# A change to a kernel

A Trainium2 kernel in raw Bass. Each change is traced through the code before it is run; then its result is given, and at the end why.

## The inputs

From the reference program:

~~~python
kernel_name = 'mk_decoder_preln_d2_seqx_r8_a92c1d'
~~~

The reference program's inputs, by name, type and shape:

~~~text
x: float32 [8, 256, 128]
ctx_2048: float32 [8, 256, 256]
mask_BxS2_fk1: float32 [8, 256]
mask_BxS2_ik0: int32 [8, 256]
L0_attn_Wq: float32 [128, 64]
L0_attn_Wk: float32 [128, 64]
L0_attn_Wv: float32 [128, 128]
L0_attn_Wg: float32 [128, 128]
L0_attn_Wgk1: float32 [128, 16]
L0_attn_Wgk2: float32 [16, 64]
L0_attn_bgk2: float32 [64]
L0_attn_norm_w: float32 [16]
L0_attn_Wo: float32 [128, 128]
L0_xattn_W_src: float32 [256, 256]
L0_xattn_b_src: float32 [256]
L0_xattn_W_tgt: float32 [128, 128]
L0_xattn_b_tgt: float32 [128]
L0_xattn_W_out: float32 [128, 256]
L0_xattn_b_out: float32 [128]
L0_ffn_router_w: float32 [128, 8]
L0_ffn_router_b: float32 [8]
L0_ffn_w1: float32 [8, 128, 1024]
L0_ffn_w2: float32 [8, 512, 128]
L1_attn_W_DQ: float32 [128, 32]
L1_attn_W_UQ: float32 [32, 128]
L1_attn_W_QR: float32 [32, 64]
L1_attn_W_DKV: float32 [128, 32]
L1_attn_W_UK: float32 [32, 128]
L1_attn_W_UV: float32 [32, 128]
L1_attn_W_KR: float32 [128, 4]
L1_attn_W_O: float32 [128, 128]
L1_xattn_b: float32 [1]
L1_ffn_w_gate: float32 [128, 8]
L1_ffn_b_gate: float32 [8]
L1_ffn_W1: float32 [8, 128, 512]
L1_ffn_b1: float32 [8, 512]
L1_ffn_W2: float32 [8, 512, 128]
L1_ffn_b2: float32 [8, 128]
~~~

## The kernel

This version passes the check below. Parts that the changes do not touch are left out, as marked.

~~~python
import numpy as np
import concourse.bass as bass
from concourse import mybir
from contextlib import ExitStack
FP32 = mybir.dt.float32
BF16 = mybir.dt.bfloat16
I32 = mybir.dt.int32
U32 = mybir.dt.uint32
ALU = mybir.AluOpType
ACT = mybir.ActivationFunctionType
AX = mybir.AxisListType
B, T, D, DC = 8, 256, 128, 256
P = 128
TILES = B * T // P
QT = 4
QN = QT * P
QUADS = TILES // QT
QB = QN // T
CHUNK = 64
GH, DK, DV = 8, 8, 16
XH, XD = 8, 16
STRIP = 32
# ... lines 23 to 25 left out
MH, MD, MR, ML = 16, 8, 4, 32
MG = MH // 4
# ... lines 28 to 32 left out
CLIP = 80.0
X_COLS, M_COLS = D + XH, D + MH
L0_PERIOD, L1_PERIOD = 57.0, 72.0
GLA_STRETCH = 1.35
def alternate(*programs):
    waiting = [[next(p), k, p] for k, p in enumerate(programs)]
# ... lines 39 to 44 left out
CONST_PLAN = [("ident", 128), ("chunk_mask", 128), ("tri", 128), ("ones", 128), ("head_mask", 8),
# ... lines 46 to 48 left out
              ("clip_mask", 3 * 128), ("lat_rope", 256), ("q_rope", 256), ("m_sel", MG * M_COLS), ("sel_rope", MG * 128)]
WEIGHT_PLAN = [("wq", 128), ("wk", 128), ("wv", 128), ("wg", 128), ("wgk1", 128), ("wgk2", 128), ("bgk", 1),
# ... lines 51 to 53 left out
               ("m_k", MG * 128), ("m_v", 128), ("m_o", 128), ("x1_b", 1), ("r1_w", EXP), ("r1_b", EXP),
# ... lines 55 to 64 left out
def build(nc, A):
    ctx = ExitStack()
    with ctx:
        def sb(name, shape, dt=FP32):
            return ctx.enter_context(nc.sbuf_tensor(name, shape, dt))
        sems = {}
        def S(name):
            if name not in sems:
                sems[name] = ctx.enter_context(nc.semaphore(name))
            return sems[name]
# ... lines 75 to 79 left out
        def W(name, rows=P, r0=0):
            a, n = WC[name]
            return wts[r0:r0 + rows, a:a + n]
# ... lines 83 to 90 left out
        def flat(t):
            return t.rearrange("p a b -> p (a b)")
# ... lines 93 to 98 left out
        ka = sb("ka", [P, MG, QN])
        vm = sb("vm", [P, QT, MH, STRIP])
        am = sb("am", [P, 2, GH, P])
        gate = sb("gate", [P, QT, D])
        ke_bd = sb("ke_bd", [P, QT, P])
        kdn = sb("kdn", [P, QT, P])
        qe_bd = sb("qe_bd", [P, 2, GH, CHUNK])
        gla_own = sb("gla_own", [P, 2 * QN])
        qe = gla_own[:, 0:QT * CHUNK].rearrange("p (j t) -> p j t", j=QT)
        st = gla_own[:, QT * CHUNK:QT * CHUNK + 3 * QB * D].rearrange("p (c b d) -> p c b d", c=3, b=QB)
        ss = sb("ss", [P, QT * GH])
        rs = sb("rs", [P, QT * GH])
        lr, absz, negz, cum = w2_part[0:4]
        go = w2_part[4:6]
        o_sb = w2_part[6].rearrange("p (a d) -> p a d", a=QT)
        g_oT = w2_part[7]
        vx = vm[:, :, 0:XH, :]
        eb, enb, ke, kd = (qa[:, g, :] for g in range(MG))
        sq = kd.rearrange("p (a d) -> p a d", a=QT)
        ctxT = sb("ctxT", [P, 2, QN])
        mask_row = sb("mask_row", [P, B * T])
        mask_bias = sb("mask_bias", [4, B * T])
        mask_col = sb("mask_col", [P, TILES])
        has = sb("has", [P, B])
        nothas = sb("nothas", [P, B])
        mask_i = mask_row[:, :].bitcast(I32)
        qs = sb("qs", [P, XG, QN])
        xn_pad = sb("xn_pad", [P, QT, XG, 4, STRIP])
        neg_max = sb("neg_max", [P, QT, XH])
        nm_rows = sb("nm_rows", [XH, QN])
        on = (sb("on0", [P, QN])[:, :], sb("on1", [P, QN])[:, :])
        x_out = sb("x_out", [P, QT, D])
        x_oT = sb("x_oT", [P, QN])
        rden = sb("rden", [P, QT, XH])
        m_rden = sb("m_rden", [P, QT, MH])
        def ks(layer, q):
            return ka[:, q % 2 * XG:(q % 2 + 1) * XG, :] if layer == 0 else ks1
        ks1 = gla_own[:, :].rearrange("p (g t) -> p g t", g=XG)
        vx1 = flat(qe_bd[:, :, :, :].rearrange("p a h i -> p a (h i)")).rearrange("p (a h d) -> p a h d", a=QT, h=XH)
        xv = (vm[:, :, XH:2 * XH, :], vx1)
        lat = flat(gate[:, :, :])
# ... lines 140 to 146 stand in the diff
        lmax = sb("lmax", [P, TILES])
        lex = sb("lex", [P, TILES, EXP])
        lsum = sb("lsum", [P, TILES])
        prob = sb("prob", [P, TILES])
        amin = sb("amin", [P, TILES])
        onehot = sb("onehot", [P, TILES, EXP])
        tie = sb("tie", [P, TILES, EXP])
        rank = sb("rank", [P, (QT + 1) * EXP])
        row_of = sb("row_of", [P, QT, EXP])
        rows_e = sb("rows_e", [P, 2, EXP])
        tiles_e = sb("tiles_e", [P, 2, EXP])
        shift_e = sb("shift_e", [P, 2, EXP])
        used_e = sb("used_e", [P, 2, EXP])
        space_e, first_e, jump_e, grown, slot_end = (
            sb(name, [P, EXP]) for name in ("space_e", "first_e", "jump_e", "grown", "slot_end"))
        opens = sb("opens", [P, QT, EXP])
        more = sb("more", [P, EXP, TILES])
        ends = sb("ends", [P, EXP])
        pos_f = sb("pos_f", [P, TILES])
        pos = sb("pos", [P, TILES], U32)
        slot_ge = sb("slot_ge", [P, SLOTS, EXP])
        slot_f = sb("slot_f", [P, SLOTS])
        slot_e = sb("slot_e", [P, SLOTS])
        turn_e = sb("turn_e", [P, SLOTS // 4], I32)
        zeros = sb("zeros", [P, 4 * D])
        hidT = pT[:, 0, :].rearrange("p (s f) -> p s f", s=2)
        xs, xsT, ys = (pT[:, 1 + k // 2, k % 2 * 512:(k % 2 + 1) * 512].rearrange("p (s d) -> p s d", s=4)
                       for k in range(3))
        act_a = am[:, 0, :, :].rearrange("p h i -> p (h i)").rearrange("p (s f) -> p s f", s=2)
        hid = am[:, 1, :, :].rearrange("p h i -> p (h i)").rearrange("p (s f) -> p s f", s=2)
        ps = ctx.enter_context(nc.psum_tensor("ps", [P, 8, 512], FP32))
        def bank(b, rows=P, r0=0):
            return ps[r0:r0 + rows, b, :]
        ident = C("ident")
        block = ctx.enter_context(nc.Block())
        def tri3(ap, k):
            return ap.rearrange("p (a b) -> p a b", a=k)
        def tiles_of(q):
            return slice(q * QT, (q + 1) * QT)
        def dve_ln_stats(v, s, n, q):
# ... lines 187 to 203 left out
        def pool_ln(g, s, n):
            g.wait_ge(S(s + "_mv"), n + 1)
            g.tensor_tensor(ve[s][:, :], mv[s][:, :, 1], C("eps")[:, 0:QT], ALU.add).then_inc(S(s + "_ve"), 1)
            g.wait_ge(S(s + "_ve"), n + 1)
            g.tensor_tensor(rstd[s][:, :], ve[s][:, :], C("neg_half")[:, 0:QT], ALU.pow).then_inc(S(s + "_rstd"), 1)
        def warm(pe, b, n):
            for _ in range(n):
                pe.matmul(bank(b), ident, cst[:, 0:QN], start=True, stop=True)
        def pe_ln(pe, s, n, q, b):
            for j in range(QT):
                pe.wait_ge(S(s + "_xn"), n * QT + j + 1)
                i = pe.transpose(bank(b)[:, j * P:(j + 1) * P], xn_all[:, q * QT + j, :], ident)
            i.then_inc(S(s + "_xnT_ps"), 1)
        def act_ln(a, s, m, b):
            a.wait_ge(S(s + "_xnT_ps"), m + 1)
            a.activation(xnT[s][:, :], bank(b), ACT.Copy).then_inc(S(s + "_xnT"), 1)
# ... lines 220 to 258 left out
        def dve_place_steps(v, n, q):
# ... lines 260 to 266 left out
            v.tensor_tensor(rows_e[:, new, :], rows0, rank[:, QT * EXP:R_COLS], ALU.add)
            v.scalar_tensor_tensor(space_e[:, :], tiles0, float(P), rows0, ALU.mult, ALU.subtract)
            sort_step(v.tensor_tensor(first_e[:, :], rows0, shift0, ALU.add))
# ... lines 270 to 273 left out
            sort_step(v.tensor_tensor(row_of[:, :, :], place, over(first_e[:, :], te, 1), ALU.add))
            yield
            sort_wait(v)
            v.tensor_reduce(tiles_e[:, new, :], more[:, :, :], AX.X, ALU.add)
# ... lines 278 to 281 left out
            v.tensor_tensor_scan(ends[:, :], C("ones")[:, 0:EXP], tiles_e[:, new, :], 0.0, ALU.mult, ALU.add)
# ... lines 283 to 286 left out
            v.tensor_tensor(jump_e[:, :], jump_e[:, :], ends[:, :], ALU.add)
            v.tensor_tensor(used_e[:, new, :], ends[:, EXP - 1:EXP].broadcast_to([P, EXP]), ends[:, :], ALU.subtract)
            sort_step(v.tensor_tensor(slot_end[:, :], used0, ends[:, :], ALU.add))
# ... lines 290 to 298 left out
            v.tensor_tensor(shift_e[:, new, :], shift0, grown[:, :], ALU.add)
            sort_step(v.tensor_tensor(row_of[:, :, :], row_of[:, :, :], opens[:, :, :], ALU.add))
            yield
            sort_wait(v)
            sort_step(v.tensor_reduce(pos_f[:, t], row_of[:, :, :], AX.X, ALU.add))
# ... lines 304 to 311 left out
            sort_step(v.tensor_reduce(slot_f[:, :], slot_ge[:, :, :], AX.X, ALU.add))
# ... lines 313 to 318 left out
            if q > 0:
                sort_step(v.tensor_tensor(slot_e[:, :], slot_e[:, :], slot_f[:, :], ALU.add))
# ... lines 321 to 328 left out
        def pe_gla(pe, q):
            at = gla_at(q)
            def scores(j, b):
                pe.wait_ge(S("qe_bd"), q * QT + j + 1)
                pe.matmul(bank(b), ke_bd[:, j, :], qe_bd[:, j % 2, :, :], start=True, stop=True)\
                  .then_inc(S("sc_ps"), 1)
            def outputs(j):
                t = j % 2
                pe.wait_ge(S("am"), 2 * (q * QT + j + 1))
                for h in range(GH):
                    i = pe.matmul(bank(5, STRIP, STRIP * (h % 4))[:, h // 4 * T + t * P:h // 4 * T + (t + 1) * P],
                                  vx[:, j, h, :], am[:, j % 2, h, :], start=True, stop=True, skip_group_check=True)
                i.then_inc(S("o_ps"), 1)
            def updates(cs):
                for c in cs:
                    for b in range(QB):
                        j, r = 2 * b + c // 2, CHUNK * (c % 2)
                        at_col = (c // 2 * QB + b) * D
                        i = pe.matmul(bank(6 + c % 2)[:, at_col:at_col + D], kdn[r:r + CHUNK, j, :],
                                      vx[r:r + CHUNK, j, :, 0:DV], start=True, stop=True)
                i.then_inc(S("u_ps"), 1)
            def to_tokens(b):
                pe.wait_ge(S("go"), QB * q + b + 1)
                for t in range(2):
                    cols = slice(t * P, (t + 1) * P)
                    for g in range(2):
                        pe.matmul(bank(7 - b)[:, cols], go[b][:, g * T + t * P:g * T + (t + 1) * P],
                                  C("x_sel")[:, g * X_COLS:g * X_COLS + D], start=(g == 0), stop=False,
                                  skip_group_check=True)
                    for c in range(max(2 * t, 1), 2 * t + 2):
                        r = CHUNK * (c % 2)
                        i = pe.matmul(bank(7 - b)[r:r + CHUNK, cols], qe[r:r + CHUNK, 2 * b + t, :],
                                      st[r:r + CHUNK, c - 1, b, :], start=False, stop=True, skip_group_check=True)
                i.then_inc(S("o_tokens"), 1)
            yield at(0)
            if q:
                pe.wait_ge(S("x_attn"), QB * q)
# ... lines 366 to 369 left out
            pe.matmul(bank(6), W("wgk1"), xnT["a"][:, :], start=True, stop=True).then_inc(S("lr_ps"), 1)
            yield at(2.5)
            for j in range(QT):
                i = pe.matmul(bank(7)[:, j * P:(j + 1) * P], xnT["a"][:, j * P:(j + 1) * P], W("wg"),
# ... lines 374 to 377 left out
            pe.matmul(bank(5), W("wgk2"), lr, start=True, stop=True).then_inc(S("z_ps"), 1)
            yield at(4.5)
            for j in range(QT):
                i = pe.matmul(bank(6)[:, j * P:(j + 1) * P], xnT["a"][:, j * P:(j + 1) * P], W("wv"),
# ... lines 382 to 385 left out
            pe.matmul(bank(5), W("wq"), xnT["a"][:, :], start=True, stop=True).then_inc(S("q_ps"), 1)
            yield at(7.6)
            pe.wait_ge(S("v_sb"), q + 1)
            pe.matmul(bank(6), W("wk"), xnT["a"][:, :], start=True, stop=True).then_inc(S("k_ps"), 1)
# ... lines 390 to 392 left out
            pe.wait_ge(S("ke_bd"), q + 1)
# ... lines 394 to 397 left out
            for j in range(QT):
                i = pe.transpose(bank(7)[:, j * P:(j + 1) * P], kd[:, j * P:(j + 1) * P], ident)
            i.then_inc(S("kdT_ps"), 1)
            yield at(16.4)
            pe.wait_ge(S("kdn"), q + 1)
# ... lines 403 to 422 left out
            to_tokens(0)
# ... lines 424 to 426 left out
            to_tokens(1)
            for b in range(QB):
                yield at(31.2 + 2.6 * b)
                pe.wait_ge(S("og"), QB * q + b + 1)
                for t in range(2):
                    i = pe.transpose(bank(5 + b)[:, t * P:(t + 1) * P], o_sb[:, 2 * b + t, :], ident)
# ... lines 433 to 435 left out
                for t in range(2):
                    j = 2 * b + t
                    i = pe.matmul(bank(7 - 2 * b)[:, t * P:(t + 1) * P], g_oT[:, j * P:(j + 1) * P], W("wo"),
                                  start=True, stop=True)
                i.then_inc(S("gla_ps"), 1)
        def act_gla(a, q):
# ... lines 442 to 446 left out
            a.activation(lr, bank(6), ACT.Copy).then_inc(S("lr_sb"), 1)
            yield at(4.3)
            a.wait_ge(S("z_ps"), q + 1)
            a.activation(absz, bank(5), ACT.Abs, bias=W("bgk")).then_inc(S("absz"), 1)
# ... lines 451 to 457 left out
            a.activation(vx[:, :, :, 0:DV], bank(6).rearrange("p (a h d) -> p a h d", a=QT, h=GH),
                         ACT.Copy).then_inc(S("v_sb"), 1)
# ... lines 460 to 465 left out
            for odd in range(2):
                r = odd * CHUNK
                i = a.activation(ke_bd[r:r + CHUNK, :, r:r + CHUNK], chunks(ke[r:r + CHUNK, :], odd), ACT.Copy)
            i.then_inc(S("ke_bd"), 1)
# ... lines 470 to 476 left out
            a.activation(kdn[:, :, :], tri3(bank(7), QT), ACT.Copy).then_inc(S("kdn"), 1)
            def copy_values(b):
                a.wait_ge(S("o_ps"), q * QT + 2 * b + 2)
                a.activation(go[b], bank(5), ACT.Copy).then_inc(S("go"), 1)
# ... lines 481 to 492 left out
            copy_values(0)
# ... lines 494 to 496 left out
            copy_values(1)
# ... lines 498 to 503 left out
            for b in range(QB):
                yield at(32.2 + 2.6 * b)
                a.wait_ge(S("goT_ps"), QB * q + b + 1)
                a.activation(g_oT[:, b * T:(b + 1) * T], bank(5 + b)[:, 0:T], ACT.Copy).then_inc(S("goT"), 1)
        def dve_gla(v, q):
# ... lines 509 to 515 left out
            v.tensor_scalar(negz, bank(5), W("bgk"), 0.0, ALU.add, ALU.min).then_inc(S("negz"), 1)
# ... lines 517 to 521 left out
            v.tensor_tensor_scan(cum, C("reset"), negz, 0.0, ALU.mult, ALU.add).then_inc(S("cum"), 1)
# ... lines 523 to 555 left out
            def carried(c):
                for b in range(QB):
                    k = b * (T // CHUNK) + c
                    i = v.scalar_tensor_tensor(st[:, c, b, :], st[:, c - 1, b, :],
                                               eb3[:, k, CHUNK - 1:CHUNK],
                                               st[:, c, b, :], ALU.mult, ALU.add)
# ... lines 562 to 580 left out
            for b in range(QB):
# ... lines 582 to 584 left out
                v.tensor_reduce(ss[:, hs], sq[:, t, :].rearrange("p a (h d) -> p (a h) d", d=DV), AX.X, ALU.add)\
# ... lines 586 to 595 left out
            for b in range(QB):
                xb = x_all[:, q * QT + 2 * b:q * QT + 2 * b + 2, :]
                yield at(33.8 + 2.6 * b)
                v.wait_ge(S("gla_ps"), QB * q + b + 1)
                v.tensor_tensor(xb, xb, bank(7 - 2 * b)[:, 0:T].rearrange("p (a d) -> p a d", a=2), ALU.add)\
                 .then_inc(S("x_attn"), 1)
        def pool_gla(g, q):
# ... lines 603 to 617 left out
            g.tensor_tensor(g4, g4, W("norm_w").unsqueeze(1).broadcast_to([P, QT * GH, DV]), ALU.mult)\
# ... lines 619 to 647 left out
        def wait_for_bank(pe, layer, q, kind, e=0):
            n = layer * QUADS + q
            at = USES[layer].index((kind, e)) - (2 if two_pairs(layer, q) else 1)
            if at < 0:
                if layer == 1:
                    pe.wait_ge(S("x_attn"), QB * (QUADS + q + 1))
# ... lines 654 to 659 left out
            elif kind == "V":
                pe.wait_ge(S("xva"), q + 1)
                pe.wait_ge(S("x_xnT"), 2 * q + 1)
            elif kind == "Q":
                pe.wait_ge(S("qf"), XG * (n + 1))
            elif kind == "M":
                pe.wait_ge(S("mx_read"), UX * n + e + 1)
            elif kind == "E":
                pe.wait_ge(S("ex_read"), UX * n + e + 1)
            elif kind == "N":
                pe.wait_ge(S("nm_rows"), QB * n + e + 1)
            elif kind == "T":
                pe.wait_ge(S("xon"), QB * n + e + 1)
            elif kind == "O":
                pe.wait_ge(S("xoT"), QB * q + e + 1)
            elif kind == "Y":
                pe.wait_ge(S("x2"), QB * n + e + 1)
            elif kind == "L":
# ... lines 678 to 680 left out
        def pe_xattn(pe, q, layer):
# ... lines 682 to 684 left out
            def strip(h):
                return h // 4, slice(STRIP * (h % 4), STRIP * (h % 4) + STRIP)
            def max_scores(e):
                b, h0 = unit(e)
                if q == QUADS - 1:
                    pe.wait_ge(S("x_attn"), QB * (layer * QUADS + QUADS))
# ... lines 691 to 695 left out
                for qt in range(2):
                    q0 = b * T + qt * P
                    for jj in range(2):
                        g, r = strip(h0 + jj)
                        i = pe.matmul(bank(use_bank(layer, "M", e, q) + jj)[:, qt * T:(qt + 1) * T], qs[r, g, q0:q0 + P],
                                      kl[r, g, b * T:(b + 1) * T], start=True, stop=True)
                i.then_inc(S("mx_ps"), 1)
            def exp_scores(e):
# ... lines 704 to 707 left out
                for kt in range(2):
                    k0 = b * T + kt * P
                    for jj in range(2):
                        g, r = strip(h0 + jj)
                        i = pe.matmul(bank(use_bank(layer, "E", e, q) + jj)[:, kt * T:(kt + 1) * T], kl[r, g, k0:k0 + P],
                                      qs[r, g, b * T:(b + 1) * T], start=True, stop=True)
                i.then_inc(S("ex_ps"), 1)
            def max_rows(b):
# ... lines 716 to 722 left out
                for t in range(2):
                    i = pe.matmul(bank(use_bank(layer, "N", b, q), XH)[:, t * P:(t + 1) * P], neg_max[:, 2 * b + t, :],
                                  ident, start=True, stop=True)
                i.then_inc(S("nm_ps"), 1)
            def values(e):
# ... lines 728 to 738 left out
                for kt in range(2):
                    for k in range(4):
                        p = pT[:, (e + 1 - k // 2) % 3, k % 2 * 512 + kt * T:k % 2 * 512 + (kt + 1) * T]
                        i = pe.matmul(bank(V_BANK[layer], STRIP, STRIP * k)[:, g * T:(g + 1) * T],
                                      xv[layer][:, 2 * b + kt, h0 + k, :], p,
                                      start=(kt == 0), stop=(kt == 1), skip_group_check=True)
                i.then_inc(S("pv"), 1)
            def to_tokens(b):
                wait_for_bank(pe, layer, q, "T", b)
                pe.wait_ge(S("xo"), QB * n + b + 1)
                for t in range(2):
                    for g in range(XG):
                        i = pe.matmul(bank(use_bank(layer, "T", b, q))[:, t * X_COLS:(t + 1) * X_COLS],
                                      on[b][:, g * T + t * P:g * T + (t + 1) * P],
                                      C("x_sel")[:, g * X_COLS:(g + 1) * X_COLS], start=(g == 0), stop=(g == XG - 1))
                i.then_inc(S("x_tokens"), 1)
            if layer == 0:
# ... lines 756 to 758 left out
                for g in range(XG):
                    for half in range(2):
                        k = (half * XG + g) * P
                        i = pe.matmul(bank(g), W("x_k")[:, k:k + P], ctxT[:, half, :],
                                      start=(half == 0), stop=(half == 1))
                    i.then_inc(S("xk_ps"), 1)
                yield at("V")
                for j in range(QT):
                    o = bank(2)[:, j * P:(j + 1) * P]
                    for half in range(2):
                        i = pe.matmul(o, ctxT[:, half, j * P:(j + 1) * P], W("x_v")[:, half * P:(half + 1) * P],
                                      start=(half == 0), stop=(half == 1))
# ... lines 771 to 776 left out
                for g in range(XG):
                    pe.matmul(bank(g), W("x_q")[:, g * P:(g + 1) * P], xnT["x"][:, :], start=True, stop=True)\
                      .then_inc(S("xq_ps"), 1)
            else:
                yield at("Q")
                wait_for_bank(pe, layer, q, "Q")
                for j in range(QT):
                    pe.wait_ge(S("x_xn"), 2 * n * QT + j + 1)
                    for g in range(XG):
                        i = pe.transpose(bank(2 + g)[:, j * P:(j + 1) * P],
                                         xn_pad[:, j, g, :, :].rearrange("p s d -> p (s d)"), ident)
# ... lines 788 to 791 left out
            for kind, e in SCORES:
# ... lines 793 to 795 left out
                elif kind == "N":
                    max_rows(e)
                elif kind == "T":
                    to_tokens(e)
# ... lines 800 to 807 left out
            if layer == 0:
                for b in range(QB):
# ... lines 810 to 812 left out
                    for t in range(2):
                        i = pe.transpose(bank(use_bank(0, "O", b))[:, t * P:(t + 1) * P], x_out[:, 2 * b + t, :], ident)
                    i.then_inc(S("xoT_ps"), 1)
                for b in range(QB):
# ... lines 817 to 819 left out
                    for t in range(2):
                        o, j = bank(use_bank(0, "Y", b))[:, t * P:(t + 1) * P], 2 * b + t
                        pe.matmul(o, xnT["x"][:, j * P:(j + 1) * P], W("x_out")[:, 0:P], start=True, stop=False)
                        i = pe.matmul(o, x_oT[:, j * P:(j + 1) * P], W("x_out")[:, P:2 * P], start=False, stop=True)
# ... lines 824 to 831 left out
            for j in range(QT):
                i = pe.matmul(bank(use_bank(layer, "R", 0, q))[:, j * EXP:(j + 1) * EXP], xnT["x"][:, j * P:(j + 1) * P],
                              W("r%d_w" % layer), start=True, stop=True)
            i.then_inc(S("lg_ps"), 1)
        def act_xattn(a, q, layer):
            n = layer * QUADS + q
            at = x_at(layer, q)
            def copy_values(b):
                a.wait_ge(S("pv"), (UX * n + UB * (b + 1)) // 2)
                a.activation(on[b], bank(V_BANK[layer]), ACT.Copy).then_inc(S("xo"), 1)
# ... lines 842 to 844 left out
            for kind, e in SCORES:
                if kind == "N":
                    yield at(kind, e, 0.5)
                    a.wait_ge(S("nm_ps"), QB * n + e + 1)
                    a.activation(nm_rows[:, e * T:(e + 1) * T], bank(use_bank(layer, "N", e, q), XH)[:, 0:T], ACT.Copy)\
                     .then_inc(S("nm_rows"), 1)
                elif kind == "E":
# ... lines 852 to 856 left out
                    out, scores = pT[:, e % 3, :].rearrange("p (a b) -> p a b", a=2), ps[:, p:p + 2, :]
                    if layer == 0:
                        i = a.activation(out, scores, ACT.Exp, scale=float(XD) ** -0.5)
                    else:
                        i = a.activation(out, scores, ACT.Exp, bias=W("x1_b"))
                    i.then_inc(S("ex_read"), 1)
                    if e == UB:
                        yield at(kind, e, 1.4)
                        copy_values(0)
                    if e == UX - 1:
                        yield at(kind, e, 2.8)
                        copy_values(1)
            if layer == 0:
                for b in range(QB):
                    yield at("O", b, 0.8)
                    a.wait_ge(S("xoT_ps"), QB * q + b + 1)
                    a.activation(x_oT[:, b * T:(b + 1) * T], bank(use_bank(0, "O", b))[:, 0:T], ACT.Copy)\
# ... lines 874 to 876 left out
        def dve_xattn(v, q, layer):
# ... lines 878 to 882 left out
            v.wait_ge(S("x_attn"), QB * (n + 1))
# ... lines 884 to 891 left out
            def keys(g):
                v.wait_ge(S("xk_ps"), XG * q + g + 1)
                v.scalar_tensor_tensor(ks(0, q)[:, g, :], bank(g), W("x_kb")[:, g:g + 1], mask_row[:, cols],
                                       ALU.add, ALU.mult).then_inc(S("kf"), 1)
# ... lines 896 to 908 left out
            for g in range(XG):
                yield at("Q", 0, 0.9 * (g + 1))
                if layer == 0:
                    v.wait_ge(S("xq_ps"), XG * n + g + 1)
                    v.scalar_tensor_tensor(qs[:, g, :], bank(g), W("x_qb")[:, g:g + 1], mask_row[:, cols],
                                           ALU.add, ALU.mult).then_inc(S("qf"), 1)
# ... lines 915 to 923 left out
            for e in range(UX):
# ... lines 925 to 928 left out
                v.tensor_reduce(neg_max[:, 2 * b:2 * b + 2, h0:h0 + 2].rearrange("p t j -> p j t"),
                                ps[:, p:p + 2, :].rearrange("p j (t k) -> p j t k", t=2), AX.X, ALU.max,
                                negate=True).then_inc(S("mx_read"), 1)
                if layer == 1 and e % UB == UB - 1:
# ... lines 933 to 935 left out
                    v.tensor_scalar(m, m, W("x1_b"), None, ALU.subtract).then_inc(S("nm_b"), 1)
            last = at("M", UX - 1, 0.7)
            for k, _ in enumerate(place):
                yield last + 0.5 * k
            for b in range(QB):
# ... lines 941 to 950 left out
                if layer == 1:
                    xb = x_all[:, q * QT + 2 * b:q * QT + 2 * b + 2, :]
                    v.wait_ge(S("xon"), QB * n + b + 1)
                    v.tensor_tensor(xb, xb, x_out[:, t, :], ALU.add).then_inc(S("x2"), 1)
            if layer == 0:
                for b in range(QB):
                    yield at("Y", b, 0.9)
                    xb = x_all[:, q * QT + 2 * b:q * QT + 2 * b + 2, :]
                    v.wait_ge(S("xout_ps"), QB * q + b + 1)
                    v.wait_ge(S("x_biased"), q + 1)
                    v.tensor_tensor(xb, xb, bank(use_bank(0, "Y", b))[:, 0:T].rearrange("p (a d) -> p a d", a=2),
                                    ALU.add).then_inc(S("x2"), 1)
# ... lines 963 to 969 left out
            v.tensor_tensor(lg[:, tiles_of(q), :],
                            bank(use_bank(layer, "R", 0, q))[:, 0:QT * EXP].rearrange("p (a e) -> p a e", a=QT),
                            W("r%d_b" % layer).unsqueeze(1).broadcast_to([P, QT, EXP]), ALU.add)\
             .then_inc(S("lg"), 1)
        def pool_xattn(g, q, layer):
            n = layer * QUADS + q
            at = x_at(layer, q)
            yield (at("K") if layer == 0 else at("Q", 0, -5)) + 1.5
            pool_ln(g, "x", 2 * n)
            if layer == 0:
                yield at("Q", 0, 3)
                g.wait_ge(S("x_bias"), 1)
                g.wait_ge(S("x_xn"), (2 * n + 1) * QT)
                xq = x_all[:, q * QT:(q + 1) * QT, :]
                g.tensor_tensor(xq, xq, W("x_ob").unsqueeze(1).broadcast_to([P, QT, D]), ALU.add)\
                 .then_inc(S("x_biased"), 1)
            if q:
                yield at("M", UX - 1, 5)
                pool_scatter(g, n - 1, q - 1)
            yield at("L", 0, -3.5)
            pool_ln(g, "x", 2 * n + 1)
        def sp_xattn(sp, q, layer):
            n = layer * QUADS + q
            if layer == 0:
                sp.wait_ge(S("mask_bias"), 1)
                sp.wait_ge(S("kf"), XG * (q + 1))
            else:
                sp.wait_ge(S("k_in"), 16 * (q + 1))
            sp.dma_start(ks(layer, q)[ROW_BIAS::STRIP, :, :],
                         mask_bias[:, q * QN:(q + 1) * QN].unsqueeze(1).broadcast_to([4, XG, QN]))\
              .then_inc(S("mask_row_in"), 16)
            if layer == 0 and q < QUADS - 1:
                sp.wait_ge(S("xv_ps"), q + 1)
                sp.dma_start(ctxT[:, :, :], A["ctxT"][:, :, (q + 1) * QN:(q + 2) * QN]).then_inc(S("ctx_in"), 16)
            for b in range(QB):
                sp.wait_ge(S("nm_rows"), QB * n + b + 1)
                for g in range(XG):
                    sp.dma_start(qs[ROW_MAX::STRIP, g, b * T:(b + 1) * T],
                                 nm_rows[4 * g:4 * g + 4, b * T:(b + 1) * T]).then_inc(S("max_in"), 16)
        def sp_context(sp, q):
            if q:
                sp.wait_ge(S("ex_ps"), UX * (QUADS + q))
            sp.dma_start(ks1, A["keys1"][:, :, q * QN:(q + 1) * QN]).then_inc(S("k_in"), 16)
            if q:
                sp.wait_ge(S("pv"), UX // 2 * (QUADS + q))
            sp.dma_start(vx1, A["values1"][:, q * QT:(q + 1) * QT, :, :]).then_inc(S("v_in"), 16)
# ... lines 1016 to 1021 stand in the diff
            return L1_PERIOD * q + M_UNIT0 + M_STEP * u
        def m_head(u, jj):
            hp = u % MU
            return u // MU, hp // 2, STRIP * (2 * (hp % 2) + jj)
        def pe_mla(pe, q):
# ... lines 1027 to 1033 stand in the diff
            pe.wait_ge(S("a_xnT"), QUADS + q + 1)
# ... lines 1035 to 1041 stand in the diff
                pe.matmul(bank(M_K_BANKS[g]), W("m_k")[:, g * P:(g + 1) * P], lat, start=True, stop=True)\
                  .then_inc(S("mk_ps"), 1)
            yield at(8)
            pe.wait_ge(S("tq"), q + 1)
            for j in range(QT):
                i = pe.matmul(bank(7)[:, j * P:(j + 1) * P], lat[:, j * P:(j + 1) * P], W("m_v"),
                              start=True, stop=True)
            i.then_inc(S("mv_ps"), 1)
            for g in range(MG):
                yield at(9.6 + 1.8 * g)
                pe.wait_ge(S("mka"), MG * q + g + 1)
                o = bank(M_K_BANKS[g])
                pe.matmul(o, W("m_q")[:, g * P:(g + 1) * P], lat, start=True, stop=False)
                pe.matmul(o, C("sel_rope")[:, g * P:(g + 1) * P], tq, start=False, stop=True)\
                  .then_inc(S("mq_ps"), 1)
            def scores(u):
                if q == 0 and u < 6:
                    warm(pe, 2, 2 if u == 0 else 1)
                if u == 0:
                    if q:
                        pe.wait_ge(S("mqa"), MG * q + 1)
# ... lines 1063 to 1110 stand in the diff
                if u < MX:
                    yield u_at(q, u)
                    scores(u)
# ... lines 1114 to 1125 stand in the diff
            act_ln(a, "a", QUADS + q, 0)
            for g in range(MG):
                yield at(5.2 + 0.9 * g)
                a.wait_ge(S("mk_ps"), MG * q + g + 1)
                a.activation(ka[:, g, :], bank(M_K_BANKS[g]), ACT.Copy).then_inc(S("mka"), 1)
            yield at(9.2)
# ... lines 1132 to 1146 stand in the diff
                    a.wait_ge(S("mpv"), MX // 2 * q + (u - 3) // 2 + 1)
# ... lines 1148 to 1162 stand in the diff
            yield at(-9)
            dve_combine(v, q, 0)
            yield at(-6)
            v.wait_ge(S("x_next"), q + 1)
            dve_ln_stats(v, "a", QUADS + q, q)
            yield at(-3)
            dve_ln_xn(v, "a", QUADS + q, q)
            yield at(2.4)
            v.wait_ge(S("lat_ps"), q + 1)
            def rope(name):
                return C(name).unsqueeze(1).broadcast_to([P, QB, T])
            v.tensor_tensor(tri3(lat, QB), tri3(bank(1), QB), rope("lat_rope"), ALU.mult)             .then_inc(S("lat"), 1)
            yield at(4.4)
            v.wait_ge(S("qr_ps"), q + 1)
            v.tensor_tensor(tri3(tq, QB), tri3(bank(7), QB), rope("q_rope"), ALU.mult)             .then_inc(S("tq"), 1)
            for g in range(MG):
                yield at(11.4 + 1.8 * g)
                v.wait_ge(S("mq_ps"), MG * q + g + 1)
                v.tensor_copy(qa[:, g, :], bank(M_K_BANKS[g])).then_inc(S("mqa"), 1)
# ... lines 1182 to 1188 stand in the diff
                                o[:, :, 0:D].rearrange("p t (h d) -> p t h d", h=MH),
                                m_rden[:, t, :].unsqueeze(3).broadcast_to([P, 2, MH, MD]), ALU.mult)                 .then_inc(S("mon"), 1)
# ... lines 1191 to 1197 stand in the diff
                    v.wait_ge(S("mp"), MX * q + u - 1)
                v.wait_ge(S("ms_ps"), MX * q + u + 1)
# ... lines 1200 to 1213 stand in the diff
            yield m_at(q)(-4.5)
            pool_ln(g, "a", QUADS + q)
        def dve_combine(v, q, layer):
            y = xn_all[:, tiles_of(q), :]
            p = prob[:, tiles_of(q)].unsqueeze(2).broadcast_to([P, QT, D])
            xb = x_all[:, tiles_of(q), :]
            v.wait_ge(S("gathered%d" % q), 16 * QT * (layer + 1))
            v.tensor_tensor(y, y, p, ALU.mult).then_inc(S("yp"), 1)
            v.wait_ge(S("yp"), q + layer * QUADS + 1)
            v.tensor_tensor(xb, y, xb, ALU.add).then_inc(S("x_next"), 1)
        def act_probs(a, layer):
            a.wait_ge(S("lless"), QUADS * (layer + 1))
            a.activation(lex[:, :, :], lg[:, :, :], ACT.Exp).then_inc(S("lex"), 1)
        def dve_slots(v, layer):
            if layer == 0:
                v.wait_ge(S("lg"), QUADS)
                for s in range(2):
                    v.memset(ys[:, 2 * s:2 * s + 2, :], 0.0).then_inc(S("y_out%d" % s), 16)
                v.memset(unused[:, 0:1], 0.0).then_inc(S("ys"), 2)
            pairs = slot_f[:, 0:SLOTS // 2]
            sort_done(v, v.scalar_tensor_tensor(pairs, slot_e[:, 0:SLOTS:2], float(EXP), slot_e[:, 1:SLOTS:2],
                                                ALU.mult, ALU.add))
            v.scalar_tensor_tensor(turn_e[:, :], pairs[:, 0:SLOTS // 2:2], float(EXP * EXP),
                                   pairs[:, 1:SLOTS // 2:2], ALU.mult, ALU.add).then_inc(S("slots"), 1)
        def dve_probs(v, layer):
            v.wait_ge(S("lex"), layer + 1)
            sort_done(v, v.tensor_reduce(lsum[:, :], lex[:, :, :], AX.X, ALU.add))
            sort_done(v, v.reciprocal(prob[:, :], lsum[:, :]))
        PER_TURN = 4
        TURNS = SLOTS // PER_TURN
        def pool_scatter(g, n, q):
            g.wait_ge(S("pos"), n + 1)
            g.wait_ge(S("x_xn"), 2 * QT * (n + 1))
            for t in range(q * QT, (q + 1) * QT):
                g.indirect_dma_start(A["sorted_x"], bass.IndirectOffsetOnAxis(ap=pos[:, t:t + 1], axis=0),
                                     xn_all[:, t, :], None).then_inc(S("scattered"), 16)
        def pool_gather(g, layer):
            for s in range(2):
                g.wait_ge(S("y_out%d" % s), 16 * ((layer + 1) * TURNS + 1))
            for t in range(TILES):
# ... lines 1254 to 1282 left out
        def pe_experts(pe, layer):
# ... lines 1284 to 1286 left out
            with pe.Fori(0, TURNS) as i:
                n = i + layer * TURNS
                def rows_in(s):
                    if s >= 2:
                        pe.wait_ge(S("ys"), PER_TURN * n + s - 1)
                    pe.transpose(bank(xsT_bank(s))[:, 0:P], xs[:, s, :], ident).then_inc(S("xsT_ps"), 1)
                def hidden(s):
                    pe.wait_ge(S("xsT"), PER_TURN * n + s + 1)
                    if layer == 0:
                        for half in range(2):
                            k = pe.matmul(bank(lane(s) + 1 + half), xsT[:, s, :],
                                          w1[:, bass.ds(es[s] * (2 * F) + half * F, F)], start=True, stop=True)
# ... lines 1299 to 1302 left out
                def turned(s):
                    pe.wait_ge(S("hid"), PER_TURN * n + s + 1)
                    for j in range(4):
                        k = pe.transpose(bank(lane(s) + 3)[:, j * P:(j + 1) * P], hid[:, s % 2, j * P:(j + 1) * P],
                                         ident)
                    k.then_inc(S("hT_ps"), 1)
# ... lines 1309 to 1324 left out
                turned(0)
                turned(1)
# ... lines 1327 to 1330 left out
                turned(2)
                turned(3)
                rows_out(2)
                rows_out(3)
        def act_experts(a, layer):
            a.wait_ge(S("slots"), layer + 1)
            with a.Fori(0, TURNS) as i:
# ... lines 1338 to 1340 left out
                def rows_in(s):
                    a.wait_ge(S("xsT_ps"), PER_TURN * n + s + 1)
                    a.activation(xsT[:, s, :], bank(xsT_bank(s))[:, 0:P], ACT.Copy).then_inc(S("xsT"), 1)
                def hidden(s):
# ... lines 1345 to 1347 left out
                    else:
                        a.activation(hid[:, s % 2, :], bank(lane(s) + 1), ACT.Copy).then_inc(S("hid"), 1)
                def turned(s):
                    a.wait_ge(S("hT_ps"), PER_TURN * n + s + 1)
                    if layer == 0:
                        a.activation(hidT[:, s % 2, :], bank(lane(s) + 3), ACT.Copy).then_inc(S("hidT"), 1)
                    else:
                        for j in range(4):
                            k = a.activation(hidT[:, s % 2, j * P:(j + 1) * P],
                                             bank(lane(s) + 3)[:, j * P:(j + 1) * P],
                                             ACT.Relu, bias=W("b1")[:, bass.ds(es[s] * 4 + j, 1)])
                        k.then_inc(S("hidT"), 1)
                for pair_of, more in ((0, True), (2, False)):
# ... lines 1361 to 1368 left out
                    turned(pair_of)
                    turned(pair_of + 1)
        def dve_experts(v, layer):
            v.wait_ge(S("slots"), layer + 1)
            with v.Fori(0, TURNS) as i:
# ... lines 1374 to 1381 left out
                for s in range(PER_TURN):
# ... lines 1383 to 1386 left out
                    else:
                        v.tensor_tensor(ys[:, s, :], bank(lane(s))[:, 0:D], W("b2")[:, bass.ds(es[s] * D, D)],
                                        ALU.add).then_inc(S("ys"), 1)
# ... lines 1390 to 1421 left out
        def _(g):
            g.memset(zeros[:, :], 0.0).then_inc(S("zeros"), 1)
            g.memset(am[:, :, :, :], 0.0).then_inc(S("cleared"), 1)
            g.memset(ke_bd[:, :, :], 0.0).then_inc(S("cleared"), 1)
# ... lines 1426 to 1439 left out
        def _(a):
# ... lines 1441 to 1445 left out
            a.activation(W("x_ob"), bank(V_BANK[0])[:, 0:P], ACT.Copy).then_inc(S("x_bias"), 1)
            def second_weights():
                yield L0_PERIOD * QUADS
                a.wait_ge(S("x_attn"), QB * QUADS)
# ... lines 1450 to 1464 left out
        def _(pe):
            pe.wait_ge(S("consts_in"), 16)
            pe.wait_ge(S("weights_in"), 16)
            pe.matmul(bank(V_BANK[0])[:, 0:P], C("ones"), W("x_ob"), start=True, stop=False)
            pe.matmul(bank(V_BANK[0])[:, 0:P], W("x_vb"), W("x_out")[:, P:2 * P], start=False, stop=True)\
# ... lines 1470 to 1480 left out
        def _(v):
# ... lines 1482 to 1501 left out
            v.tensor_scalar(nothas[:, :], has[:, :], -1.0, 1.0, ALU.mult, ALU.add).then_inc(S("mask1"), 1)
# ... lines 1503 to 1520 left out
def constants():
# ... lines 1522 to 1527 left out
    put("ident", np.eye(P))
# ... lines 1529 to 1535 left out
    lim = np.where(p[:, None] <= p[None], CLIP, -BIG)
    put("clip_mask", np.concatenate([lim, np.full((P, P), CLIP), lim], 1))
# ... lines 1538 to 1542 left out
    lat = np.zeros((P, T), np.float32)
    lat[0:64] = 1.0
    lat[64:64 + MR], lat[96:96 + MR] = cos4, sin4
    put("lat_rope", lat)
    put("q_rope", np.concatenate([np.tile(cos4, (MH, 1)), np.tile(sin4, (MH, 1))]))
    def to_tokens(heads, size):
        sel = np.zeros((P, heads // 4, D + heads), np.float32)
        for h in range(heads):
            for d in range(size):
                sel[STRIP * (h % 4) + d, h // 4, h * size + d] = 1.0
            sel[STRIP * (h % 4) + XD, h // 4, D + h] = 1.0
        return sel
    put("x_sel", to_tokens(XH, XD))
    put("m_sel", to_tokens(MH, MD))
    sel = np.zeros((P, MG, P), np.float32)
    for h in range(MH):
        for d in range(MR):
            for half in range(2):
                sel[64 * half + h * MR + d, h // 4, STRIP * (h % 4) + MD + d] = 1.0
# ... lines 1562 to 1570 left out
def weights(I):
# ... lines 1572 to 1575 left out
    def strips(m, heads, size, rows=P, r0=0):
        out = np.zeros((rows, heads // 4, 4, STRIP), np.float32)
# ... lines 1578 to 1591 left out
    kt = strips(src[0:D].T, XH, XD, rows=DC)
    put("x_k", np.stack([kt[0:P], kt[P:]], 1))
    put("x_v", np.stack([src[D:].T[0:P], src[D:].T[P:]], 1))
    for name, bias, one in (("x_qb", I["L0_xattn_b_tgt"], ROW_BIAS), ("x_kb", I["L0_xattn_b_src"][0:D], ROW_MAX)):
        col = np.zeros((XG, 4, STRIP), np.float32)
# ... lines 1597 to 1611 left out
    mk = strips(I["L1_attn_W_UK"], MH, MD, r0=ML).reshape(P, MG, 4, STRIP)
# ... lines 1613 to 1619 left out
    put("m_o", I["L1_attn_W_O"])
# ... lines 1621 to 1626 left out
def kernel(**inputs):
# ... lines 1628 to 1631 left out
    I = {k: np.asarray(v) for k, v in inputs.items()}
    ctx = I["ctx_2048"].reshape(TILES, P, DC)
    ctxT = I["ctx_2048"].reshape(B * T, 2, P).transpose(2, 1, 0)
    rows = np.arange(P) % STRIP
    mask = np.array(np.broadcast_to(I["mask_BxS2_fk1"].reshape(1, B * T), (P, B * T)))
    mask[(rows == ROW_BIAS) | (rows == ROW_MAX)] = 1.0
    values1 = np.ones((P, TILES, XH, STRIP), np.float32)
    values1[:, :, :, 0:XD] = ctx[:, :, D:].transpose(1, 0, 2).reshape(P, TILES, XH, XD)
    keys1 = np.zeros((4, STRIP, XG, B * T), np.float32)
# ... lines 1641 to 1670 left out
~~~

## The check

Each version is built for the chip and then run in the instruction-level simulator with its race detector on. The run must end, and the outputs must be finite and agree with the reference within bounds. A version can fail by a data race, a semaphore race, a deadlock, NaN or inf, wrong values, a read of memory that it has not written, or a refusal by the build. The simulator fills memory that was never written with NaN and refuses most reads of bytes that still belong to an earlier tile. The race detector takes semaphore waits and drains, with what follows from them, as order. Queue order serves between TensorE's matmuls and transposes, except in the row-tile case below; on another engine it does not order a compute instruction's write after an earlier compute instruction's read, whatever the distance. It also counts as data races, when nothing orders them, two engines on one PSUM bank and 32-partition quadrant, reads included; two matmuls from different row tiles of one tiling mode into one bank and quadrant; and two Pool instructions in which different Q7 cores both read or both write the same 16 partitions, the cores being counted from each operand's start partition. A wait on an engine's compute instruction covers its earlier compute instructions. Most reads of SBUF or PSUM bytes last written under another tensor's name are refused, padding included.

## Change 1, to the kernel above

~~~diff
--- before.py
+++ after.py
@@ -140,7 +140,7 @@
         pTm = w2[:, 0:3072].rearrange("p (u c) -> p u c", u=3)
         tq = w2_part[6]
         m_out = w2_part[7].rearrange("p (a d) -> p a d", a=QT)
-        m_on = (flat(ke_bd[:, :, :]), flat(kdn[:, :, :]))
+        m_on = ((flat(ke_bd[:, :, :]), flat(kdn[:, :, :])), (tq, lat))
         m_oT = x_oT
         cl = am[:, :, :, :].rearrange("p a h i -> p a (h i)")
         lg = sb("lg", [P, TILES, EXP])
@@ -1016,6 +1016,7 @@
         MU = MH // 2
         MX = QB * MU
         M_K_BANKS, M_UNIT0, M_STEP = (0, 4, 5, 1), 18.0, 2.4
+        M_PAIRS = ((0, 1), (5, 7))
         def m_at(q):
             return lambda t: L1_PERIOD * q + t
         def u_at(q, u):
@@ -1027,7 +1028,7 @@
             at = m_at(q)
             yield at(0)
             if q:
-                pe.wait_ge(S("ms_read"), MX * q)
+                pe.wait_ge(S("x_attn"), QB * (QUADS + q))
             warm(pe, 0, 2)
             pe_ln(pe, "a", QUADS + q, q, 0)
             yield at(1.5)
@@ -1035,7 +1036,6 @@
             pe.matmul(bank(1), W("m_lat"), xnT["a"][:, :], start=True, stop=True).then_inc(S("lat_ps"), 1)
             yield at(3.4)
             pe.wait_ge(S("lat"), q + 1)
-            pe.wait_ge(S("x_attn"), QB * (QUADS + q))
             pe.matmul(bank(7), W("m_qr"), lat, start=True, stop=True).then_inc(S("qr_ps"), 1)
             for g in range(MG):
                 yield at(4.3 + 0.9 * g)
@@ -1063,48 +1063,48 @@
                         warm(pe, 0, 3)
                     pe.wait_ge(S("mqa"), MG * (q + 1))
                     pe.wait_ge(S("mva"), q + 1)
-                else:
-                    pe.wait_ge(S("ms_read"), MX * q + u)
+                elif u >= 2:
+                    pe.wait_ge(S("ms_read"), MX * q + u - 1)
                 for lo, to in ((0, slice(0, T)), (P, slice(T, T + P))):
                     for jj in range(2):
                         b, g, r = m_head(u, jj)
-                        i = pe.matmul(bank(jj)[:, to], ka[r:r + STRIP, g, b * T + lo:b * T + lo + P],
+                        i = pe.matmul(bank(M_PAIRS[u % 2][jj])[:, to], ka[r:r + STRIP, g, b * T + lo:b * T + lo + P],
                                       qa[r:r + STRIP, g, b * T + lo:(b + 1) * T], start=True, stop=True)
                 i.then_inc(S("ms_ps"), 1)
             def values(u):
                 b, hp = u // MU, u % MU
-                if u == MU:
-                    pe.wait_ge(S("mo"), 4 * q + 2)
+                if u % 4 == 0:
+                    pe.wait_ge(S("mo"), 4 * q + u // 4)
                 pe.wait_ge(S("mp"), MX * q + u + 2)
                 g = hp // 2
                 for kt, lo, to in ((0, 0, T), (1, T, T + P)):
                     for k in range(4):
-                        o = bank(4 + g // 2, STRIP, STRIP * k)[:, g % 2 * T + kt * P:(g % 2 + 1) * T]
+                        o = bank(4, STRIP, STRIP * k)[:, g % 2 * T + kt * P:(g % 2 + 1) * T]
                         p = pTm[:, (u + k // 2) % 3, k % 2 * 512 + lo:k % 2 * 512 + to]
                         i = pe.matmul(o, vm[:, 2 * b + kt, 2 * hp + k, :], p, start=(kt == 0), stop=(kt == 1),
                                       skip_group_check=True)
                 i.then_inc(S("mpv"), 1)
             def to_tokens(b):
-                if b == 1:
-                    pe.wait_ge(S("x_attn"), QB * (QUADS + q) + 1)
+                pe.wait_ge(S("ms_read"), MX * (q + 1) - 1)
                 pe.wait_ge(S("mo"), 4 * q + 2 * b + 2)
                 for t in range(2):
                     for g in range(MG):
-                        i = pe.matmul(bank(7)[:, t * M_COLS:(t + 1) * M_COLS],
-                                      m_on[g // 2][:, g % 2 * T + t * P:g % 2 * T + (t + 1) * P],
+                        i = pe.matmul(bank(b)[:, t * M_COLS:(t + 1) * M_COLS],
+                                      m_on[b][g // 2][:, g % 2 * T + t * P:g % 2 * T + (t + 1) * P],
                                       C("m_sel")[:, g * M_COLS:(g + 1) * M_COLS], start=(g == 0),
                                       stop=(g == MG - 1))
                 i.then_inc(S("m_tokens"), 1)
             def project(b):
+                pe.wait_ge(S("ms_read"), MX * (q + 1))
                 pe.wait_ge(S("mon"), QB * q + b + 1)
                 for t in range(2):
-                    i = pe.transpose(bank(7)[:, t * P:(t + 1) * P], m_out[:, 2 * b + t, :], ident)
+                    i = pe.transpose(bank(M_PAIRS[1][b])[:, t * P:(t + 1) * P], m_out[:, 2 * b + t, :], ident)
                 i.then_inc(S("moT_ps"), 1)
             def out(b):
                 pe.wait_ge(S("moT"), QB * q + b + 1)
                 for t in range(2):
                     j = 2 * b + t
-                    i = pe.matmul(bank(7)[:, t * P:(t + 1) * P], m_oT[:, j * P:(j + 1) * P], W("m_o"),
+                    i = pe.matmul(bank(b)[:, t * P:(t + 1) * P], m_oT[:, j * P:(j + 1) * P], W("m_o"),
                                   start=True, stop=True)
                 i.then_inc(S("mout_ps"), 1)
             for u in range(MX + 2):
@@ -1114,12 +1114,19 @@
                 if u >= 3 and u % 2:
                     yield u_at(q, u) + 1
                     values(u - 3)
-                if u >= MU + 3 and u < MU + 6:
-                    yield u_at(q, u) + 1.7
-                    (to_tokens, project, out)[u - MU - 3](0)
-            for k, step in enumerate((to_tokens, project, out)):
-                yield u_at(q, MX + 2) + 1.5 + 2 * k
-                step(1)
+                if u == MX:
+                    yield u_at(q, u) + 1
+                    to_tokens(0)
+            yield u_at(q, MX + 2) + 0.3
+            project(0)
+            yield u_at(q, MX + 2) + 1.5
+            to_tokens(1)
+            yield u_at(q, MX + 2) + 2.5
+            out(0)
+            yield u_at(q, MX + 2) + 3.5
+            project(1)
+            yield u_at(q, MX + 2) + 5.5
+            out(1)
         def act_mla(a, q):
             at = m_at(q)
             yield at(0.6)
@@ -1132,15 +1139,12 @@
             a.wait_ge(S("mv_ps"), q + 1)
             a.activation(vm[:, :, :, 0:MD], bank(7).rearrange("p (a h d) -> p a h d", a=QT, h=MH),
                          ACT.Copy).then_inc(S("mva"), 1)
-            def copy_values(b):
-                a.wait_ge(S("mpv"), (MX * q + MU * (b + 1)) // 2)
-                if b == 1:
-                    a.wait_ge(S("m_tokens"), QB * q + 1)
-                for c in range(2):
-                    a.activation(m_on[c], bank(4 + c), ACT.Copy).then_inc(S("mo"), 1)
+            def copy_values(half):
+                a.wait_ge(S("mpv"), MX // 2 * q + 2 * (half + 1))
+                a.activation(m_on[half // 2][half % 2], bank(4), ACT.Copy).then_inc(S("mo"), 1)
             def turned(b):
                 a.wait_ge(S("moT_ps"), QB * q + b + 1)
-                a.activation(m_oT[:, b * T:(b + 1) * T], bank(7)[:, 0:T], ACT.Copy).then_inc(S("moT"), 1)
+                a.activation(m_oT[:, b * T:(b + 1) * T], bank(M_PAIRS[1][b])[:, 0:T], ACT.Copy).then_inc(S("moT"), 1)
             for u in range(MX):
                 yield u_at(q, u) + 2
                 if u >= 3:
@@ -1148,15 +1152,14 @@
                 a.wait_ge(S("ms_read"), MX * q + u + 1)
                 view = [t.rearrange("p (a b) -> p a b", a=2)[:, :, 0:3 * P] for t in (pTm[:, u % 3, :], cl[:, u % 2, :])]
                 a.activation(view[0], view[1], ACT.Exp, scale=float(MD + MR) ** -0.5).then_inc(S("mp"), 1)
-                if u == MU + 1:
+                if u % 4 == 1 and u > 1:
                     yield u_at(q, u) + 2.2
-                    copy_values(0)
-                if u == MU + 4:
-                    yield u_at(q, u) + 2.2
-                    turned(0)
+                    copy_values(u // 4 - 1)
             yield u_at(q, MX + 1) + 2
-            copy_values(1)
-            yield u_at(q, MX + 2) + 4
+            copy_values(3)
+            yield u_at(q, MX + 2) + 1.4
+            turned(0)
+            yield u_at(q, MX + 2) + 4.4
             turned(1)
         def dve_mla(v, q):
             at = m_at(q)
@@ -1182,7 +1185,7 @@
             def tokens(b):
                 t = slice(2 * b, 2 * b + 2)
                 v.wait_ge(S("m_tokens"), QB * q + b + 1)
-                o = bank(7)[:, 0:2 * M_COLS].rearrange("p (t c) -> p t c", t=2)
+                o = bank(b)[:, 0:2 * M_COLS].rearrange("p (t c) -> p t c", t=2)
                 v.reciprocal(m_rden[:, t, :], o[:, :, D:M_COLS]).then_inc(S("mden"), 1)
                 v.wait_ge(S("mden"), QB * q + b + 1)
                 v.tensor_tensor(m_out[:, t, :].rearrange("p t (h d) -> p t h d", h=MH),
@@ -1191,7 +1194,7 @@
             def added(b):
                 v.wait_ge(S("mout_ps"), QB * q + b + 1)
                 xb = x_all[:, q * QT + 2 * b:q * QT + 2 * b + 2, :]
-                v.tensor_tensor(xb, xb, bank(7)[:, 0:T].rearrange("p (a d) -> p a d", a=2), ALU.add)                 .then_inc(S("x_attn"), 1)
+                v.tensor_tensor(xb, xb, bank(b)[:, 0:T].rearrange("p (a d) -> p a d", a=2), ALU.add)                 .then_inc(S("x_attn"), 1)
             for u in range(MX):
                 yield u_at(q, u) + 0.9
                 if u >= 2:
@@ -1200,14 +1203,12 @@
                 out = cl[:, u % 2, :].rearrange("p (a c) -> p a c", a=2)
                 v.scalar_tensor_tensor(out[:, :, 0:3 * P], ps[:, 0:2, 0:3 * P], -CLIP,
                                        C("clip_mask").unsqueeze(1).broadcast_to([P, 2, 3 * P]), ALU.max, ALU.min)                 .then_inc(S("ms_read"), 1)
-                if u == MU + 3:
-                    yield u_at(q, u) + 2.3
-                    tokens(0)
-                if u == MU + 5:
-                    yield u_at(q, u) + 2.3
-                    added(0)
+            yield u_at(q, MX) + 2
+            tokens(0)
             yield u_at(q, MX + 2) + 2.5
             tokens(1)
+            yield u_at(q, MX + 2) + 4
+            added(0)
             yield u_at(q, MX + 2) + 6.5
             added(1)
         def pool_mla(g, q):
~~~

### Trace

1. Hunks in order.
- `m_on` becomes two pairs: (ke_bd, kdn) for b=0 and (tq, lat) for b=1.
- `M_PAIRS = ((0, 1), (5, 7))` is new.
- At the head of `pe_mla` the wait on `ms_read` becomes the wait on `x_attn`, and the later `x_attn` wait goes away.
- `scores(u)` writes banks `M_PAIRS[u % 2][jj]`. It waits on `ms_read` only for u >= 2, for >= MX*q+u-1.
- `values` uses bank 4 alone, with a `mo` wait every fourth u.
- `to_tokens(b)` uses bank b, `project(b)` bank 5 or 7, and `out(b)` bank b. The three are rescheduled behind the unit loop.
- On the Activation engine, `copy_values(half)` runs four times and `turned(b)` reads bank 5 or 7.
- On the Vector engine, `tokens` and `added` read bank b and come after the loop.
- The clip instruction in `dve_mla` appears only as context, with `ps[:, 0:2, 0:3 * P]`.

2. Aliasing of `m_on[1] = (tq, lat)`. Both are 512 columns wide per partition, as bank 4 is. The Tensor engine reads tq and lat in the m_qr, m_k, m_q, sel_rope and m_v matmuls, all issued before `scores(0)`. The Activation engine writes tq only in `copy_values(2)`, after `mpv` >= 8q+6, and a wait on a later matmul covers the earlier ones. The next quad's Vector write of lat waits on `lat_ps`. The matmul behind that signal follows `x_attn` >= QB*(QUADS+q), which needs `out(1)`, itself behind `to_tokens(1)`. The aliasing is ordered.

3. Head of the quad. With q=1, `warm` and `pe_ln` write bank 0 after both `added` reads of quad 0. `added(1)` is the last Vector instruction of the quad on these banks, so one wait covers banks 0 and 1 and the earlier reads of 5 and 7. Bank 7 for m_qr was last read by `turned(1)`, whose `moT` precedes `out(1)`. The removed wait is subsumed.

4. Bank 4 by hand, q=0, MU=8, MX=16.
- values(0) waits mo >= 0, values(2) has no mo wait, and they fill halves g%2 = 0 and 1.
- `copy_values(0)` comes at u=5 and waits mpv >= 2.
- values(4) is issued at Tensor trip u=7 and waits mo >= 1, which `copy_values(0)` gives.
- values(8) waits mo >= 2, from the copy at u=9 that needs mpv >= 4, that is values(6) at trip 9. values(8) is at trip 11.
- values(12) at trip 15 waits mo >= 3, from the copy at u=13.
- The last copy waits mpv >= 8, from values(14) at trip 17.

The Activation wait in unit u=7 is mpv >= 3, met by values(4), whose mo was produced at u=5. No cycle appears.

5. Score banks, first trips, q=0.
- scores(0) writes banks 0 and 1 and raises ms_ps to 1.
- scores(1) has neither branch: u=1 is not 0 and not >= 2. It writes banks 5 and 7. Their earlier readers, mqa for bank 5 and mva for bank 7, are covered by the waits at u=0. ms_ps becomes 2.
- scores(2) waits `ms_read` >= 16*0+2-1 = 1 and writes banks 0 and 1.

Which banks does the Vector engine read for u=1?

6. The clip line is printed in full: `v.scalar_tensor_tensor(out[:, :, 0:3 * P], ps[:, 0:2, 0:3 * P], -CLIP,`. It carries neither plus nor minus, and its slice does not depend on u. For u=1 it waits `ms_ps` >= 2 and reads banks 0 and 1, not 5 and 7. Lines printed between the wait and the clip define `out`; the few that are left out cannot change the literal slice 0:2.

7. Ordering of that read against scores(2). The Vector read for u=1 is what raises ms_read to 2. scores(2) needs only ms_read >= 1, which the u=0 clip gives. Could another wait on the Tensor queue stand between them? At u=2 no `values` call runs, since it needs u >= 3 and odd u, and `to_tokens(0)` is at u == MX. In the other direction, the u=1 clip waits only for ms_ps >= 2, so it is not placed after scores(2) either.

The matmuls of scores(2) write banks 0 and 1, columns 0:384, on all partitions, while the clip reads exactly those columns. Nothing orders the pair. The Trainium skill, in its PSUM page, says that a TensorE write and a VectorE read of one bank and quadrant at once is a collision, and the check counts the pair as a data race.

8. A middle trip repeats it. scores(8) waits ms_read >= 7, given by the clip of u=6, while the clip of u=7 still reads banks 0 and 1. At the end, `to_tokens(0)` writes bank 0 after ms_read >= 15, while the clip of u=15 reads banks 0 and 1 and makes the sixteenth increment. The threshold MX*(q+1)-1 was reckoned with u=15 living in banks 5 and 7, so this is another unordered pair.

9. Values, if the run went on. Odd units would clip the scores of unit u-1 or u+1, so heads of odd hp would receive another head pair's probabilities. Banks 0 and 1 were written before, so no NaN follows. The outputs would differ widely from the reference, but that shows only in the final comparison.

10. Remaining places. `out(0)` writes bank 0 after `moT`, which follows `mon`, which follows the Vector read of the tokens. `to_tokens(1)` in bank 1 waits mo >= 4q+4. `project` waits ms_read >= MX*(q+1) before touching banks 5 and 7. `tokens(1)` precedes `added(0)` on the Vector queue, and the Tensor queue has `to_tokens(1)` before `out(0)`, so no hang. Operands stay legal: each output fits one bank, with 2*M_COLS = 288 columns.

11. Weighing. The stale slice `ps[:, 0:2, 0:3 * P]` causes two faults: an unordered access on banks 0 and 1 from the clip of u=1 against scores(2), and wrong probabilities for odd units. The missing order exists on every schedule and is met in the first quad, long before outputs are compared. The forecast is a data race reported on PSUM bank 0 or 1, with wrong values behind it.

Verdict before the run: it fails with a data race (chance of passing: 2 in 100).

### Result

The version failed with a data race.

~~~text
PsumBankConflict: PSUM bank conflict (core 0): DVE READ(ps) and the earlier PE WRITE(ps) both use PSUM bank 0, partitions 0-31, and nothing orders them: the earlier instruction is PE instruction #1288 and engine DVE is only synchronized with PE instructions through #1284.
Prior Instruction I-3289 :  PE Matmult out=[dt.float32@ps_set+256:[[4096, 128], [1, 128]]] in=[dt.float32@qa_set+640:[[2048, 32], [1, 128]], dt.float32@ka_set+640:[[2048, 32], [1, 128]]] start_tensor_calc=True stop_tensor_calc=True tile_size=(32, 128) tile_position=(0, 0) 
Current Instruction I-6044 : DVE TensorScalarPtr wait:S[ms_ps]>=2 out=[dt.float32@am_set+1024:[[2048, 128], [512, 2], [1, 384]]] in=[dt.float32@ps_set:[[4096, 128], [512, 2], [1, 384]], -80, dt.float32@cst_set+1552:[[3536, 128], [0, 2], [1, 384]]] op0=AluOpType.max reverse0=False op1=AluOpType.min reverse1=False apply_transpose=False is_tensor_scalar_addr=False is_scalar_tensor_tensor=True is_tensor_tensor_scan=False negate_second_output=False  update:S[ms_read]++1
~~~

## Trying a fix

Step 6 of the trace names the fault: the clip of u=1 (I-6044, waiting `ms_ps` >= 2) still reads `ps[:, 0:2, 0:3 * P]`. PE instruction #1288 (I-3289) belongs to `scores(2)`, beyond #1284. The slice must follow `M_PAIRS[u % 2]`; a later wait would leave odd units' values wrong.

~~~diff
--- before.py
+++ after.py
@@ -1202,5 +1202,6 @@
                 v.wait_ge(S("ms_ps"), MX * q + u + 1)
                 out = cl[:, u % 2, :].rearrange("p (a c) -> p a c", a=2)
-                v.scalar_tensor_tensor(out[:, :, 0:3 * P], ps[:, 0:2, 0:3 * P], -CLIP,
+                b0, b1 = M_PAIRS[u % 2]
+                v.scalar_tensor_tensor(out[:, :, 0:3 * P], ps[:, b0:b1 + 1:b1 - b0, 0:3 * P], -CLIP,
                                        C("clip_mask").unsqueeze(1).broadcast_to([P, 2, 3 * P]), ALU.max, ALU.min)                 .then_inc(S("ms_read"), 1)
             yield u_at(q, MX) + 2
~~~

Even clips read 0:2:1 and odd clips 5:8:2, so `ms_read` >= MX*q+u-1 now covers the last reader of the pair that `scores(u)` overwrites, and `to_tokens(0)` may follow clip 14. Shapes stay [P, 2, 384]. The remaining risks are the two-bank stride, if the conflict check counted bank 6 as well, and a left-out user of `tq` or `lat` that the first fault hid. The printed waits close, so a pass is likely. Chance of passing: 88 in 100.

The patched version passed the check.

The pass confirms in the simulator that the stepped slice `ps[:, b0:b1 + 1:b1 - b0, 0:3 * P]` builds and leaves no reported conflict; the patched version was not run on a chip. The patch cures the fault: each clip reads its own unit's pair. It adds no wait and gives up no part of the change. The feared count of bank 6 and a hidden fault through `tq` or `lat` did not appear. The printed code shows no further place to mend.

## Why change 1 failed

The case turns on the check's rule for two engines on one PSUM bank and 32-partition quadrant, reads included. Before the change `pe.wait_ge(S("ms_read"), MX * q + u)` protected these lines: every clip finished before the next scores.

A chip is harmed too: where the two accesses overlap in time, the PSUM page gives a collision error and mostly wrong read data, and odd units would clip the wrong scores anyway (not run).

The trace in hindsight. The forecast before the run was right, by the true cause. Steps 5 to 7 decided it; steps 5 and 7 hold, and so does what step 6 reads from the clip line. Two details are false and change nothing: step 1 puts all three Tensor steps behind the unit loop, but `to_tokens(0)` is inside it at `u == MX`, and step 6 speaks of lines left out between the wait and the clip, where none are.

Step 8's second pair, `to_tokens(0)` on bank 0 against the clip of u=15, is real by the code: 15 increments suffice for the Tensor engine, and the clip makes the sixteenth. It was not reported. The patched version lacks it, because that clip reads banks 5 and 7. Step 9's wrong values were not seen in the run, which stopped at the conflict, and the new slice removes them too. The pass bears out, in the simulator, the aliasing of `tq` and `lat`, the `mo` counts of step 4 on bank 4 and the new order of the tail.

To carry over. When a change makes a PSUM producer alternate between bank pairs and loosens its wait by one unit, check that every reader's bank slice alternates in step, including readers that the diff shows only as context. Check too that one slice reaches exactly both banks of each pair: two banks that are not adjacent need a step.
